# A change to a kernel

A Trainium2 kernel in raw Bass. Each change is traced through the code before it is run; then its result is given, and at the end why.

## The inputs

From the reference program:

~~~python
kernel_name = 'mk_prb_d1_jaxref_r8_cb12b9'
~~~

The reference program's inputs, by name, type and shape:

~~~text
L0_attn_x: float32 [2, 1024, 128]
L0_attn_wq: float32 [128, 1024]
L0_attn_wk_down: float32 [128, 64]
L0_attn_wv_down: float32 [128, 64]
L0_attn_wk_up: float32 [32, 128]
L0_attn_wv_up: float32 [32, 128]
L0_attn_wo: float32 [1024, 128]
L0_ffn_Wqkv: float32 [6, 128, 3072]
L0_ffn_q_scale: float32 [6, 64]
L0_ffn_k_scale: float32 [6, 64]
L0_ffn_Wo: float32 [6, 1024, 128]
L0_ffn_ln_g: float32 [6, 128]
L0_ffn_ln_b: float32 [6, 128]
L0_ffn_W1: float32 [6, 128, 682]
L0_ffn_b1: float32 [6, 682]
L0_ffn_W2: float32 [6, 341, 128]
L0_ffn_b2: float32 [6, 128]
~~~

## The kernel

This version passes the check below. Parts that the changes do not touch are left out, as marked.

~~~python
from contextlib import ExitStack
import numpy as np
import concourse.bass as bass
from concourse import mybir
F32 = mybir.dt.float32
ALU = mybir.AluOpType
ACT = mybir.ActivationFunctionType
AXX = mybir.AxisListType.X
P = 128
B, T, D = 2, 1024, 128
NT = T // P
TILES = B * NT
# ... lines 13 to 15 left out
DEPTH, LH, LD, WIN = 6, 16, 64, 32
HALF = LD // 2
NG = LH // 4
NP = LH // 2
NW = P // WIN
QK_SCALE = 8.0
FF = int(D * 4 * 2 / 3)
FJ = [(0, 128), (128, 128), (256, FF - 256)]
CH = 512
NC = B * T // CH
CR = 8
NEG = -1.0e30
C_ID, C_CEN, C_CAUS, C_ONE, C_CAP, C_MEAN = 0, 128, 256, 384, 416, 416 + 64 * NT
C_N = C_MEAN + 1
(V_QA, V_QB, V_KA, V_KB, V_G, V_B, V_B1A, V_B1G, V_B2) = 0, 1, 2, 3, 4, 5, 6, 9, 12
V_N = 13
def shape_constants():
# ... lines 33 to 37 left out
    c[:, C_CAUS:C_CAUS + P] = np.where(i[None, :] <= i[:, None], 3.0e38, NEG)
# ... lines 39 to 41 left out
    for n in range(NT):
        ok = inside & ((i[:, None] >= WIN) | (k >= WIN)) if n == 0 else inside
        c[:, C_CAP + 64 * n:C_CAP + 64 * (n + 1)] = np.where(ok, 3.0e38, NEG)
# ... lines 45 to 56 left out
def build(nc, x, wq, wkd, wvd, wku, wvuT, wo, wqkv, lwo, w1, w2, par, cst_d, tab_d, out):
    ctx = ExitStack()
    with ctx:
# ... lines 60 to 64 left out
        parv = sb("parv", [P, V_N])
        scales = sb("scales", [P, 4])
        Wqkv = sb("Wqkv", [P, 3 * LH * LD])
        Wo = sb("Wo", [P, NP, D])
        W1 = sb("W1", [P, 2 * FF])
        W2 = sb("W2", [P, 3, D])
        tabs = sb("tabs", [P, 2, 2, 2, T])
        ident = cst[:, C_ID:C_ID + P]
# ... lines 73 to 76 left out
        X = sb("X", [P, B, T + 1])
# ... lines 78 to 80 left out
        kd = [arena[:, 4096 * i:4096 * (i + 1)].rearrange("p (j h t) -> p j h t", j=2 * NG, h=4)
# ... lines 82 to 84 left out
        vs = sb("vs", [P, 2, LH * LD])
        xs = sb("xs", [P, 2, P])
        qr = sb("qr", [P, 2 * NG, P])
        kr = sb("kr", [P, 2 * NG, P])
        sq = sb("sq", [P, 2, CH])
        swp = sb("swp", [P, 2, CH])
        ssc = sb("ssc", [P, 2 * P])
        rs = sb("rs", [P, 4, 2 * LH])
        rke = sb("rke", [P, NG, 4, HALF])
        rq8 = sb("rq8", [P, LH])
        prob = sb("prob", [P, 2, LH * 64])
        nmax = sb("nmax", [P, LH])
        den = sb("den", [P, LH])
        ptile = sb("ptile", [P, NP, P])
        osb = sb("osb", [P, LH, LD])
        otile = sb("otile", [P, NP, P])
        fs = sb("fs", [P, CH])
        xc = sb("xc", [P, CH])
        fsq = sb("fsq", [P, CH])
# ... lines 104 to 115 stand in the diff
        gpt = arena[:, 6144:10240].rearrange("p (h k t) -> p h k t", h=REP, k=NT)
        gwo = arena[:, 10240:11264].rearrange("p (h n) -> p h n", h=GH)
# ... lines 118 to 127 left out
        gst = ssc
        banks = ctx.enter_context(nc.psum_tensor("banks", [P, 8 * 512], F32))
        def bk(i):
            return banks[:, 512 * i:512 * i + 512]
        def two(i):
            return banks[:, 512 * i:512 * i + 1024]
        scores_ps = two(3).rearrange("p (h k) -> p h k", h=LH)
        outputs_ps = two(5).rearrange("p (h d) -> p h d", h=LH)
        counted = {
            "pe": ("ln_xT wvo_mm lq_mm lk_mm lkk_mm lvl_mm ls_mm lt_mm ly_mm lo_mm v_mm u_mm ss_mm qs_mm ssT_mm "
                   "rkb_mm s_mm pt_mm pv_mm ot_mm wo_mm f_mu f_rb f_var f_a f_g f_out_mm fin_mm").split(),
            "act": ("xs_cp x_init wvo_cp lx_cp lq_cp lkl_cp lvl_cp ls_exp lt_cp ly_cp v_cp u_sq s_exp pt_cp ot_cp ss_cp qs_cp rk_cp f_re f_xc "
                   "f_sq f_gl").split(),
            "dve": ("lo_add st_bn st_ag st_eps ln_x ls_cap ls_max ls_neg ls_rec ls_nrm u_c u_s rs_0 rs_n rs_f ss_cl rqT_cp k_nrm "
                   "s_cap s_max s_sum s_inv o_nrm wo_add zeroed_v f_cp f_eps f_xn f_aff f_h x_new "
# ... lines 143 to 146 left out
        def credit(eng, name):
            for n in counted[name]:
                eng.sem_inc(s[n], CR)
        c_in, w_in, ffw_in, qkvw_in, tab_in = (sem(n) for n in ("c_in", "w_in", "ffw_in", "qkvw_in", "tab_in"))
# ... lines 151 to 173 stand in the diff
        def groups(i):
            return (i + 4) // 4
# ... lines 176 to 179 left out
        def _(sp):
# ... lines 181 to 206 left out
            with sp.Fori(0, DEPTH) as layer:
                sp.wait_ge(s["x_new"], CR + layer * NC + NC)
# ... lines 209 to 215 stand in the diff
                        sp.wait_ge(s["k_nrm"], CR + G * 2 + 2)
                        for h in range(4):
                            sp.dma_start(kd[par_][32 * h:32 * h + 32, :, h, :], kr[32 * h:32 * h + 32, :, :]).then_inc(kd_in[par_], 16)
                        sp.wait_ge(s["pv_mm"], CR + G - 1)
                        sp.wait_ge(s["v_cp"], CR + G * 2 + 2)
                        for o in range(2):
                            r = 64 * o
                            src = vs[:, par_, 512 * o:512 * (o + 1)]
                            prev = vs[:, 1 - par_, 512 * o:512 * (o + 1)]
                            for w in range(NW):
                                sp.dma_start(vd[par_][r + 32:r + 64, w, o, :], src[32 * w:32 * w + 32, :]).then_inc(vd_in[par_], 16)
                                before = src[32 * w - 32:32 * w, :] if w else prev[96:128, :]
                                sp.dma_start(vd[par_][r:r + 32, w, o, :], before).then_inc(vd_in[par_], 16)
                slots(sp, layer, slot)
# ... lines 230 to 241 left out
        def _(pool):
            credit(pool, "pool")
            pool.memset(X[:, :, 0:1], 0.0).then_inc(s["zeroed"], 1)
# ... lines 245 to 247 left out
            def scale_tables(layer):
                pool.wait_ge(tab_in, layer * 144 + 144)
                for kind in range(2):
                    for fn in range(2):
                        for hf in range(2):
                            v = 2 * kind + hf
                            pool.tensor_tensor(tabs[:, kind, fn, hf, :], tabs[:, kind, fn, hf, :],
                                               scales[:, v:v + 1].to_broadcast([P, T]), ALU.mult).then_inc(s["tab_sc"], 1)
# ... lines 256 to 258 left out
            pool.wait_ge(s["lq_mm"], CR + B * KV * 8)
            pool.memset(ssc[:, :], 0.0).then_inc(s["zeroed"], 1)
# ... lines 261 to 267 stand in the diff
                        pool.wait_ge(s["u_s"], CR + G * 4 + u + 1)
                        dst = kr[:, 4 * u:4 * u + 4, :] if u < 2 else qr[:, 4 * (u - 2):4 * (u - 2) + 4, :]
                        pool.tensor_tensor(dst, dst, swp[:, u % 2, :].rearrange("p (j t) -> p j t", j=4),
                                           ALU.add).then_inc(s["u_rot"], 1)
                    if a:
                        add(0)
                        add(1)
                    if b:
                        sm3 = prob[:, 1 - par_, :].rearrange("p (i h k) -> p i h k", i=2, h=LH // 2)
                        for i in range(2):
                            pool.wait_ge(s["s_max"], CR + G * 2 - 1 + i)
                            m = nmax[:, 8 * i:8 * i + 8].rearrange("p (h o) -> p h o", o=1).to_broadcast([P, LH // 2, 64])
                            pool.tensor_tensor(sm3[:, i, :, :], sm3[:, i, :, :], m, ALU.subtract).then_inc(s["s_sub"], 1)
                        pool.wait_ge(s["rqT_cp"], CR + G)
                        for i in range(2):
                            pool.wait_ge(s["s_sub"], CR + G * 2 - 1 + i)
                            r = rq8[:, 8 * i:8 * i + 8].rearrange("p (h o) -> p h o", o=1).to_broadcast([P, LH // 2, 64])
                            pool.tensor_tensor(sm3[:, i, :, :], sm3[:, i, :, :], r, ALU.mult).then_inc(s["s_rq"], 1)
                    if a:
                        add(2)
                        add(3)
                slots(pool, layer, slot)
                scale_tables(layer + 1)
        @block.scalar
        def _(act):
            credit(act, "act")
            for g4 in range(TILES // 4):
                act.wait_ge(s["ln_xT"], CR + g4 + 1)
                b, t0 = divmod(4 * g4, NT)
                ins = act.activation(X[:, b, 1 + P * t0:1 + P * (t0 + 4)], bk(g4 % 2), ACT.Copy)
# ... lines 298 to 300 left out
            with act.Fori(0, B * KV) as it:
# ... lines 302 to 316 left out
                def exps(j):
# ... lines 318 to 321 left out
                    act.activation(gp[:, j % 2, 0:n], two(2 * (j % 2))[:, 0:n], ACT.Exp, bias=gst[:, 8 + j % 2:9 + j % 2],
# ... lines 323 to 347 left out
            def shift(layer, n, par_):
                act.wait_ge(s["x_new"], CR + layer * NC + n // 4 + 1)
                act.wait_ge(s["u_mm"], CR + (layer * TILES + n) * 4 - 4)
# ... lines 351 to 357 stand in the diff
                        square(G, 0)
                        square(G, 1)
                    if c:
                        for i in range(2):
# ... lines 362 to 367 stand in the diff
                        act.wait_ge(s["rs_n"], CR + (layer * (TILES + 1) + n + 1) * 11)
                        act.activation(rke[:, :, :, :].rearrange("p g h r -> p (g h) r"),
                                       rs[:, 2, LH:2 * LH].rearrange("p (h o) -> p h o", o=1).to_broadcast([P, LH, HALF]),
                                       ACT.Copy).then_inc(s["rk_cp"], 1)
                        act.wait_ge(vd_in[1 - par_], CR + (GK + par_) * 256)
                        for i in range(2):
                            act.wait_ge(s["v_mm"], CR + G * 2 + i + 1)
                            act.activation(vs[:, par_, 512 * i:512 * (i + 1)], bk(i), ACT.Copy).then_inc(s["v_cp"], 1)
                        if more:
                            shift(layer, n + 1, 1 - par_)
                        square(G, 2)
# ... lines 379 to 392 stand in the diff
                        act.wait_ge(s["qs_mm"], CR + G * 2 + u - 1)
                    else:
                        act.wait_ge(s["ss_mm"], CR + G * 2 + u - 1)
                    act.activation(sq[:, u % 2, :], bk(u % 2), ACT.Square).then_inc(s["u_sq"], 1)
                def ln_square(c):
                    F = layer * NC + c
                    act.wait_ge(s["f_mu"], CR + F + 1)
                    act.wait_ge(s["f_xn"], CR + F)
# ... lines 401 to 420 stand in the diff
                        ln_square(c + 2)
        @block.vector
        def _(dve):
            credit(dve, "dve")
            def rsqrt(w, n, name, count):
                x, h, y, q = (w[:, k, 0:n] for k in range(4))
                dve.tensor_scalar(h, x, -0.5, None, ALU.mult).then_inc(s[name], 1)
                dve.tensor_scalar(y.bitcast(mybir.dt.int32), x.bitcast(mybir.dt.int32), -0.5, float(0x5F3759DF),
                                  ALU.mult, ALU.add).then_inc(s[name], 1)
                for k in range(3):
                    dve.wait_ge(s[name], count + 3 * k + 2)
                    dve.tensor_tensor(q, y, y, ALU.mult).then_inc(s[name], 1)
                    dve.wait_ge(s[name], count + 3 * k + 3)
                    dve.tensor_tensor(q, q, h, ALU.mult).then_inc(s[name], 1)
                    dve.wait_ge(s[name], count + 3 * k + 4)
                    dve.scalar_tensor_tensor(y, q, 1.5, y, ALU.add, ALU.mult).then_inc(s[name], 1)
                dve.wait_ge(s[name], count + 11)
# ... lines 438 to 446 left out
            dve.tensor_scalar(rs[:, 0, 0:TILES], ag[:, :, 1], 1e-5, None, ALU.add).then_inc(s["st_eps"], 1)
            dve.wait_ge(s["st_eps"], CR + 1)
            rsqrt(rs, TILES, "rs_0", CR)
            xln = prob[:, :, :].rearrange("p a (t d) -> p (a t) d", d=D)
            for t in range(TILES):
                dve.tensor_scalar(xln[:, t, :], res[:, t, :], ag[:, t, 0:1], rs[:, 2, t:t + 1], ALU.subtract, ALU.mult)\
                   .then_inc(s["ln_x"], 1)
            dve.wait_ge(s["x_init"], CR + TILES // 4)
            dve.sem_inc(s["x_new"], NC)
            def add_out(it, i):
# ... lines 457 to 459 left out
                dve.tensor_tensor(r, bk(7)[:, 0:D], r, ALU.add).then_inc(s["lo_add"], 1)
# ... lines 461 to 492 left out
            with dve.Fori(0, DEPTH) as layer:
                dve.wait_ge(s["tab_sc"], CR + layer * 8 + 8)
                def rotate(G, GK, n, par_, u):
# ... lines 496 to 498 left out
                    if u < 2:
                        dve.wait_ge(kd_in[1 - par_], CR + (GK + par_) * 64)
                        dst = kr[:, 4 * u:4 * u + 4, :]
# ... lines 502 to 508 left out
                    dve.wait_ge(s["u_rot"], CR + G * 4 + u - 1)
                    sw = swp[:, u % 2, :].rearrange("p (g a t) -> p g a t", g=2, a=2)[:, :, ::-1, :]
# ... lines 511 to 517 stand in the diff
                    if a:
                        rotate(G, GK, n, par_, 0)
                        rotate(G, GK, n, par_, 1)
                    if d:
                        dve.wait_ge(s["wo_mm"], CR + G - 2)
                        at = column(n - 3) + 1
                        dve.tensor_tensor(X1f[:, bass.ds(at, P)], bk(7)[:, 0:P], Xf[:, bass.ds(at, P)], ALU.add)\
                           .then_inc(s["wo_add"], 1)
                    if c:
                        dve.wait_ge(s["s_exp"], CR + G - 1)
# ... lines 528 to 533 stand in the diff
                        dve.wait_ge(s["rk_cp"], CR + G)
# ... lines 535 to 540 stand in the diff
                        dve.wait_ge(s["s_rq"], CR + G * 2 - 2)
                        dve.tensor_scalar(rq8[:, :], rs[:, 2, 0:LH], QK_SCALE, None, ALU.mult).then_inc(s["rqT_cp"], 1)
                        cap = cst[:, bass.ds(((n - 1) % NT) * 64 + C_CAP, 64)]
                        dve.wait_ge(s["pt_mm"], CR + G * 2 - 4)
                        for i in range(2):
                            dve.wait_ge(s["s_mm"], CR + G * 2 - 1 + i)
                            dve.tensor_tensor(sm3[:, i, :, :], bk(3 + i).rearrange("p (h k) -> p h k", h=LH // 2),
                                              cap.rearrange("p (o k) -> p o k", o=1).to_broadcast([P, LH // 2, 64]),
# ... lines 549 to 553 left out
                    if a:
                        dve.wait_ge(s["rkb_mm"], CR + G + 1)
                        dve.wait_ge(s["u_rot"], CR + G * 4 + 2)
                        rk = bk(2).rearrange("p (g o t) -> p g o t", g=NG, o=1)
                        for i in range(2):
                            k4 = kr[:, 4 * i:4 * i + 4, :].rearrange("p (g a) t -> p g a t", g=2)
                            dve.tensor_tensor(k4, rk[:, 2 * i:2 * i + 2, :, :].to_broadcast([P, 2, 2, P]), k4, ALU.mult)\
                               .then_inc(s["k_nrm"], 1)
                    if c:
                        dve.wait_ge(s["pv_mm"], CR + G - 1)
                        dve.wait_ge(s["s_inv"], CR + G - 1)
                        dve.tensor_tensor(osb[:, :, :], outputs_ps,
                                          den[:, :].rearrange("p (h o) -> p h o", o=1).to_broadcast([P, LH, LD]),
                                          ALU.mult).then_inc(s["o_nrm"], 1)
# ... lines 568 to 573 stand in the diff
                    dve.wait_ge(s["wo_add"], CR + layer * TILES + (c + 1) * CH // P)
                    dve.wait_ge(s["f_mu"], CR + F)
                    dve.tensor_copy(fs[0:64, :], X1[0:64, b, 1 + t0:1 + t0 + CH]).then_inc(s["f_cp"], 1)
                    dve.tensor_copy(fs[64:128, :], X1[64:128, b, t0:t0 + CH]).then_inc(s["f_cp"], 1)
                def variance(c):
# ... lines 579 to 587 stand in the diff
                    dve.tensor_tensor(xn[:, :], rstd_ps(c), xc[:, :], ALU.mult).then_inc(s["f_xn"], 1)
                    dve.wait_ge(s["f_xn"], CR + F + 1)
                    dve.tensor_scalar(xn[:, :], xn[:, :], parv[:, V_G:V_G + 1], parv[:, V_B:V_B + 1], ALU.mult, ALU.add)\
                       .then_inc(s["f_aff"], 1)
                def gated(c, j):
                    F = layer * NC + c
                    m = FJ[j][1]
                    dve.wait_ge(s["f_a"], CR + F * 3 + j + 1)
                    dve.wait_ge(s["f_gl"], CR + F * 3 + j + 1)
# ... lines 597 to 629 stand in the diff
                dve.tensor_tensor(r4, bk(g4 % 2).rearrange("p (t d) -> p t d", t=4), r4, ALU.add).then_inc(s["fin_add"], 1)
        @block.tensor
        def _(pe):
            credit(pe, "pe")
            def mm(o, l, r, start=True, stop=True):
                return pe.matmul(o, l, r, start=start, stop=stop)
            pe.wait_ge(c_in, 16)
            xln = prob[:, :, :].rearrange("p a (t d) -> p (a t) d", d=D)
            for g4 in range(TILES // 4):
# ... lines 639 to 641 left out
                for k in range(4):
                    ins = pe.transpose(bk(g4 % 2)[:, P * k:P * k + P], xln[:, 4 * g4 + k, :], ident)
                ins.then_inc(s["ln_xT"], 1)
            pe.wait_ge(lat_w, 48)
            for kv in range(KV):
                for h in range(REP):
                    ins = mm(bk(2)[32 * h:32 * h + 32, D * kv:D * kv + D], gwvu, gwo[:, kv * REP + h, :])
                ins.then_inc(s["wvo_mm"], 1)
            with pe.Fori(0, B * KV) as it:
# ... lines 651 to 654 left out
                for i in range(8):
                    if i >= 2:
                        pe.wait_ge(s["lq_cp"], CR + it * 8 + i - 1)
                    mm(bk(i % 2), gwq[:, P * (i // 2):P * (i // 2) + P], gx[:, 512 * (i % 2):512 * (i % 2) + 512])\
                        .then_inc(s["lq_mm"], 1)
                for i in range(2):
                    ins = mm(bk(2 + i)[0:LAT, :], gwk, gx[:, 512 * i:512 * (i + 1)])
# ... lines 662 to 664 left out
                for i in range(2):
                    ins = mm(bk(4 + i), gwku, gkl[:, 512 * i:512 * (i + 1)])
                ins.then_inc(s["lkk_mm"], 1)
                pe.wait_ge(s["ly_cp"], CR + it * NT)
                for t in range(NT):
                    ins = mm(bk(6)[:, LAT * t:LAT * t + LAT], gx[:, P * t:P * t + P], gwv)
# ... lines 671 to 673 left out
                def scores(j):
# ... lines 675 to 678 left out
                    for k in range(0, n, 512):
                        w = min(512, n - k)
                        ins = mm(two(2 * (j % 2))[:, k:k + w], gq[:, h, P * i:P * i + P], gk[:, k:k + w])
                    ins.then_inc(s["ls_mm"], 1)
                def finish(j):
                    i, h = bodies[j]
                    pe.wait_ge(s["ls_nrm"], CR + it * len(bodies) + j + 1)
                    for g in range(groups(i)):
                        k = done_groups(j) + g
                        if k >= 2:
                            pe.wait_ge(s["lt_cp"], CR + it * NTR + k - 1)
                        for q in range(min(4, i + 1 - 4 * g)):
                            kb = 4 * g + q
                            ins = pe.transpose(bk(4 + k % 2)[:, P * q:P * q + P], gp[:, j % 2, P * kb:P * kb + P], ident)
                        ins.then_inc(s["lt_mm"], 1)
                def outputs(i):
# ... lines 695 to 697 left out
                    for kb in range(i + 1):
                        for hh in range(REP):
                            ins = mm(bk(6)[32 * hh:32 * hh + 32, 256:256 + P], gvl[:, kb, :], gpt[:, hh, kb, :],
                                     kb == 0, kb == i)
                    ins.then_inc(s["ly_mm"], 1)
                def project(i):
                    pe.wait_ge(s["ly_cp"], CR + it * NT + i + 1)
                    pe.wait_ge(s["lo_add"], CR + it * NT + i)
                    mm(bk(7)[:, 0:D], gy, gvo[:, bass.ds(it % KV, 1), :].rearrange("p a n -> p (a n)")).then_inc(s["lo_mm"], 1)
                scores(0)
                scores(1)
                for j in range(len(bodies)):
# ... lines 710 to 714 left out
                    finish(j)
# ... lines 716 to 721 left out
            with pe.Fori(0, DEPTH) as layer:
                def unit(G, par_, u):
# ... lines 724 to 727 left out
                    first = (2 * NG if u < 2 else 0) + 4 * (u % 2)
                    for j in range(4):
                        w = Wqkv[:, (first + j) * P:(first + j + 1) * P]
                        ins = mm(bk(u % 2)[:, P * j:P * j + P], w, xs[:, par_, :])
                    ins.then_inc(s["u_mm"], 1)
                def square_sums(G, u, into, name):
                    pe.wait_ge(s["u_sq"], CR + G * 4 + u + 1)
                    for gg in range(2):
                        g = 2 * (u % 2) + gg
                        for a_ in range(2):
                            ins = mm(into[32 * g:32 * g + 32, :], ones4,
                                     sq[:, u % 2, P * (2 * gg + a_):P * (2 * gg + a_ + 1)], a_ == 0, a_ == 1)
                    ins.then_inc(s[name], 1)
                def score_half(q, i):
                    for g in range(2 * i, 2 * i + 2):
                        half = bk(3 + i)[:, 256 * (g % 2):256 * (g % 2) + 256].rearrange("p (h k) -> p h k", h=4)
                        for a_ in range(2):
                            j = 2 * g + a_
                            for w in range(NW):
                                o = half[32 * w:32 * w + 32, :, :]
                                l = qr[:, j, 32 * w:32 * w + 32]
                                if w:
                                    ins = mm(o, l, kd[q][:, j, :, 32 * w - 32:32 * w + 32], a_ == 0, a_ == 1)
                                else:
                                    pe.matmul(o[:, :, 0:32], l, kd[1 - q][:, j, :, 96:128], start=a_ == 0,
                                              stop=a_ == 1, skip_group_check=True)
# ... lines 754 to 760 stand in the diff
                        pe.wait_ge(s["xs_cp"], CR + G * 2 + 2)
                        unit(G, par_, 0)
                        unit(G, par_, 1)
                    if d:
                        pe.wait_ge(s["ot_cp"], CR + (G - 2) * 2)
                        for k in range(NP):
                            ins = mm(bk(7)[:, 0:P], Wo[:, k, :], otile[:, k, :], k == 0, k == NP - 1)
                        ins.then_inc(s["wo_mm"], 1)
                    if c:
                        pe.wait_ge(s["s_exp"], CR + G - 1)
                        pe.wait_ge(s["ot_cp"], CR + G * 2 - 4)
                        for i in range(2):
                            for k in range(4):
# ... lines 774 to 779 stand in the diff
                        square_sums(G, 1, bk(2)[:, P:2 * P], "ss_mm")
                    if b:
# ... lines 782 to 784 left out
                        score_half(1 - par_, 0)
                    if a or b:
                        pe.wait_ge(s["qs_cp"], CR + G)
                        if a:
                            pe.wait_ge(s["ss_cp"], CR + G + 1)
                        pe.transpose(bk(2)[:, 0:P], ssc[:, 0:P], ident)
                        pe.transpose(bk(2)[:, P:2 * P], ssc[:, P:2 * P], ident).then_inc(s["ssT_mm"], 1)
                    if b:
                        score_half(1 - par_, 1)
                    if a:
                        for i in range(2):
                            pe.wait_ge(s["u_s"], CR + G * 4 + 1 + i)
                            mm(bk(i), xs[:, par_, :], Wqkv[:, 2048 + 512 * i:2048 + 512 * (i + 1)]).then_inc(s["v_mm"], 1)
                        pe.wait_ge(s["rk_cp"], CR + G + 1)
                        for g in range(NG):
                            ins = pe.transpose(bk(2)[:, P * g:P * g + P], rke[:, g, :, :].rearrange("p h r -> p (h r)"), ident)
                        ins.then_inc(s["rkb_mm"], 1)
                    if c:
                        pe.wait_ge(vd_in[par_], CR + GK * 256)
                        for i in range(2):
                            pe.wait_ge(s["pt_cp"], CR + (G - 2) * 2 + i + 1)
                            for k in range(4):
                                for w in range(NW):
                                    pr = 4 * i + k
                                    rhs = vd[par_][:, w, :, 64 * pr:64 * pr + 64]
                                    ins = mm(bk(5 + i)[32 * w:32 * w + 32, P * k:P * k + P].rearrange("p (o d) -> p o d", o=2),
                                             ptile[:, pr, 32 * w:32 * w + 32], rhs)
                        ins.then_inc(s["pv_mm"], 1)
                    if a:
                        unit(G, par_, 2)
# ... lines 815 to 820 stand in the diff
                    for i in range(2):
                        if a and i:
                            square_sums(G, 3, bk(7)[:, 0:P], "qs_mm")
                            pe.wait_ge(s["qs_cp"], CR + G + 1)
                        if c:
                            for k in range(4):
                                pr = 4 * i + k
# ... lines 828 to 833 stand in the diff
                    pe.wait_ge(s["f_cp"], CR + F * 2 + 2)
                    if c == 0:
                        pe.wait_ge(s["u_s"], CR + (layer + 1) * TILES * 4)
                    else:
                        pe.wait_ge(s["f_sq"], CR + F)
                    mm(centred_ps(c), centre, fs[:, :]).then_inc(s["f_mu"], 1)
                def var(c):
                    F = layer * NC + c
                    pe.wait_ge(s["f_sq"], CR + F + 1)
                    pe.wait_ge(s["f_xn"], CR + F)
                    for k in range(4):
                        ins = mm(rstd_ps(c)[:, k:k + 1], fsq[:, P * k:P * k + P], meanw)
                    ins.then_inc(s["f_var"], 1)
                def rstd_rows(c):
                    F = layer * NC + c
                    pe.wait_ge(s["f_re"], CR + F + 1)
                    for k in range(4):
                        ins = pe.transpose(rstd_ps(c)[:, P * k:P * k + P], fre[:, k, :], ident)
                    ins.then_inc(s["f_rb"], 1)
                def up(c, j):
                    F = layer * NC + c
                    j0, m = FJ[j]
                    pe.wait_ge(s["f_aff"], CR + F + 1)
# ... lines 857 to 894 stand in the diff
                    pe.wait_ge(s["fin_add"], CR + g4 - 1)
                b, t0 = divmod(4 * g4, NT)
                for k in range(4):
                    ins = pe.transpose(bk(g4 % 2)[:, P * k:P * k + P], X[:, b, 1 + P * (t0 + k):1 + P * (t0 + k + 1)], ident)
                ins.then_inc(s["fin_mm"], 1)
_OUT = ("out_0_dram", (B, T, D))
def kernel(L0_attn_x, L0_attn_wq, L0_attn_wk_down, L0_attn_wv_down, L0_attn_wk_up, L0_attn_wv_up, L0_attn_wo,
# ... lines 902 to 906 left out
    w = a(L0_ffn_Wqkv).reshape(DEPTH, D, 3, NG, 4, 2, HALF)
    qk = w[:, :, 0:2].transpose(0, 1, 2, 3, 5, 4, 6).reshape(DEPTH, D, -1)
    v = a(L0_ffn_Wqkv)[:, :, 2 * LH * LD:].reshape(DEPTH, D, NP, 2, LD).transpose(0, 1, 3, 2, 4).reshape(DEPTH, D, -1)
# ... lines 910 to 915 left out
    par[:, :, V_G], par[:, :, V_B], par[:, :, V_B2] = a(L0_ffn_ln_g), a(L0_ffn_ln_b), a(L0_ffn_b2)
    for j, (j0, m) in enumerate(FJ):
        par[:, 0:m, V_B1A + j] = a(L0_ffn_b1)[:, j0:j0 + m]
        par[:, 0:m, V_B1G + j] = a(L0_ffn_b1)[:, FF + j0:FF + j0 + m]
    cst, tabs = shape_constants()
    ins = {
        "x": a(L0_attn_x),
        "wq": a(L0_attn_wq).reshape(D, KV, REP * GD).transpose(1, 0, 2),
        "wkd": a(L0_attn_wk_down).reshape(D, KV, LAT).transpose(1, 0, 2),
        "wvd": a(L0_attn_wv_down).reshape(D, KV, LAT).transpose(1, 0, 2),
        "wku": a(L0_attn_wk_up),
# ... lines 927 to 946 left out
~~~

## The check

Each version is built for the chip and then run in the instruction-level simulator with its race detector on. The run must end, and the outputs must be finite and agree with the reference within bounds. A version can fail by a data race, a semaphore race, a deadlock, NaN or inf, wrong values, a read of memory that it has not written, or a refusal by the build. The simulator fills memory that was never written with NaN and refuses most reads of bytes that still belong to an earlier tile.

## Change 1, to the kernel above

~~~diff
--- before.py
+++ after.py
@@ -104,12 +104,8 @@
         fr = sb("fr", [P, 4, NT])
         fre = sb("fre", [P, 4, P])
         xn = sb("xn", [P, CH])
-        gl = [ptile[:, 0:4, :].rearrange("p a b -> p (a b)"),
-              ptile[:, 4:8, :].rearrange("p a b -> p (a b)"),
-              osb[:, 0:8, :].rearrange("p a b -> p (a b)")]
-        hb = [otile[:, 0:4, :].rearrange("p a b -> p (a b)"),
-              otile[:, 4:8, :].rearrange("p a b -> p (a b)"),
-              osb[:, 8:16, :].rearrange("p a b -> p (a b)")]
+        gl = [sq[:, 0, :], sq[:, 1, :], kr[:, 0:4, :].rearrange("p a b -> p (a b)")]
+        hb = [swp[:, 0, :], swp[:, 1, :], kr[:, 4:8, :].rearrange("p a b -> p (a b)")]
         gq = arena[:, 0:4096].rearrange("p (h t) -> p h t", h=REP)
         gk = arena[:, 4096:5120]
         gx = arena[:, 5120:6144]
@@ -151,23 +147,26 @@
         xl_in, lat_w, lat_wq, out_in = (sem(n) for n in ("xl_in", "lat_w", "lat_wq", "out_in"))
         kd_in, vd_in = [sem("kd_in0"), sem("kd_in1")], [sem("vd_in0"), sem("vd_in1")]
         block = ctx.enter_context(nc.Block())
-        def slots(eng, layer, slot, after=lambda n: None):
+        def slots(eng, layer, slot, after=lambda n, where: None):
+            def steps(n):
+                return lambda where: after(n, where)
             def flags(n):
-                return n < TILES, 1 <= n <= TILES, 2 <= n <= TILES + 1, n >= 3, n + 1 < TILES
+                return n < TILES, 1 <= n <= TILES, 2 <= n <= TILES + 1, n >= 3, n + 1 < TILES, steps(n)
             for n in range(4):
                 slot(layer, n // 2, n % 2, *flags(n))
             with eng.Fori(2, TILES // 2 - 1) as k:
-                slot(layer, k, 0, True, True, True, True, True)
-                slot(layer, k, 1, True, True, True, True, True)
+                slot(layer, k, 0, True, True, True, True, True, lambda where: None)
+                slot(layer, k, 1, True, True, True, True, True, lambda where: None)
             for n in range(TILES - 2, TILES + 3):
                 slot(layer, n // 2, n % 2, *flags(n))
-                after(n)
         def column(n):
             return n * P + n // NT
         def centred_ps(c):
-            return bk(2) if c else bk(0)
+            return bk((0, 4, 2, 2)[c])
         def rstd_ps(c):
-            return bk(7) if c else bk(1)
+            return bk((1, 1, 7, 7)[c])
+        def out_ps(c):
+            return bk((2, 5, 6, 5)[c])
         Xf = X[:, :, :].rearrange("p b t -> p (b t)")
         X1f = X1[:, :, :].rearrange("p b t -> p (b t)")
         bodies = [(i, h) for i in range(NT) for h in range(REP)]
@@ -209,7 +208,7 @@
                 sp.dma_start(parv[:, :], par[bass.ds(layer, 1), :, :].rearrange("a p n -> p (a n)")).then_inc(w_in, 16)
                 sp.dma_start(W1[:, :], w1[bass.ds(layer, 1), :, :].rearrange("a p n -> p (a n)")).then_inc(ffw_in, 16)
                 sp.dma_start(W2[:, :, :], w2[bass.ds(layer, 1), :, :, :].rearrange("a p k n -> p (a k) n")).then_inc(ffw_in, 16)
-                def slot(layer, k, par_, a, b, c, d, more):
+                def slot(layer, k, par_, a, b, c, d, more, step):
                     n = k * 2 + par_
                     G, GK = layer * TILES + n, layer * (TILES // 2) + k
                     if a:
@@ -261,7 +260,7 @@
             for i in range(2):
                 pool.memset(arena[:, 4096 * i:4096 * (i + 1)], 0.0).then_inc(s["zeroed"], 1)
             with pool.Fori(0, DEPTH) as layer:
-                def slot(layer, k, par_, a, b, c, d, more):
+                def slot(layer, k, par_, a, b, c, d, more, step):
                     n = k * 2 + par_
                     G, GK = layer * TILES + n, layer * (TILES // 2) + k
                     def add(u):
@@ -351,7 +350,7 @@
                 act.activation(xs[0:64, par_, :], Xf[0:64, bass.ds(column(n) + 1, P)], ACT.Copy).then_inc(s["xs_cp"], 1)
                 act.activation(xs[64:128, par_, :], Xf[64:128, bass.ds(column(n), P)], ACT.Copy).then_inc(s["xs_cp"], 1)
             with act.Fori(0, DEPTH) as layer:
-                def slot(layer, k, par_, a, b, c, d, more):
+                def slot(layer, k, par_, a, b, c, d, more, step):
                     n = k * 2 + par_
                     G, GK = layer * TILES + n, layer * (TILES // 2) + k
                     if a:
@@ -362,6 +361,7 @@
                             act.wait_ge(s["pt_mm"], CR + (G - 2) * 2 + i + 1)
                             act.activation(ptile[:, 4 * i:4 * i + 4, :], bk(5 + i).rearrange("p (k t) -> p k t", k=4),
                                            ACT.Copy).then_inc(s["pt_cp"], 1)
+                    step("mid")
                     if a:
                         act.wait_ge(s["ss_mm"], CR + G * 2 + 2)
                         act.activation(ssc[:, P:2 * P], bk(2)[:, P:2 * P], ACT.Copy).then_inc(s["ss_cp"], 1)
@@ -379,14 +379,20 @@
                         square(G, 3)
                         act.wait_ge(s["qs_mm"], CR + G * 2 + 2)
                         act.activation(ssc[:, 0:P], bk(7)[:, 0:P], ACT.Copy).then_inc(s["qs_cp"], 1)
-                    if b:
+                    def exponentials():
                         act.wait_ge(s["s_rq"], CR + G * 2)
                         act.activation(prob[:, 1 - par_, :], prob[:, 1 - par_, :], ACT.Exp).then_inc(s["s_exp"], 1)
+                    if b and a:
+                        exponentials()
+                    step("late")
                     if c:
                         for i in range(2):
                             act.wait_ge(s["ot_mm"], CR + (G - 2) * 2 + i + 1)
                             act.activation(otile[:, 4 * i:4 * i + 4, :], bk(5 + 2 * i).rearrange("p (k t) -> p k t", k=4),
                                            ACT.Copy).then_inc(s["ot_cp"], 1)
+                    if b and not a:
+                        exponentials()
+                    step("end")
                 def square(G, u):
                     act.wait_ge(s["u_mm"], CR + G * 4 + u + 1)
                     if u < 2:
@@ -401,20 +407,38 @@
                     act.activation(xc[:, :], centred_ps(c), ACT.Copy).then_inc(s["f_xc"], 1)
                     act.activation(fsq[:, :], centred_ps(c), ACT.Square).then_inc(s["f_sq"], 1)
                 def spread_rstd(c):
-                    act.wait_ge(s["rs_f"], CR + (layer * NC + c + 1) * 11)
-                    act.activation(fre[:, :, :], fr[:, 2, 0:4].rearrange("p (t o) -> p t o", o=1).to_broadcast([P, 4, P]),
+                    if c:
+                        act.wait_ge(s["rs_f"], CR + (layer * (NC - 1) + c) * 11)
+                        rstd = fr[:, 2, 0:4]
+                    else:
+                        act.wait_ge(s["rs_n"], CR + (layer + 1) * (TILES + 1) * 11)
+                        rstd = rs[:, 2, LH:LH + 4]
+                    act.activation(fre[:, :, :], rstd.rearrange("p (t o) -> p t o", o=1).to_broadcast([P, 4, P]),
                                    ACT.Copy).then_inc(s["f_re"], 1)
+                def gelu(c, j):
+                    F, m = layer * NC + c, FJ[j][1]
+                    act.wait_ge(s["f_g"], CR + F * 3 + j + 1)
+                    act.wait_ge(s["f_h"], CR + F * 3 + j - 2)
+                    act.activation(gl[j][0:m, :], bk(3 + j % 2)[0:m, :], ACT.Gelu,
+                                   bias=parv[0:m, V_B1G + j:V_B1G + j + 1]).then_inc(s["f_gl"], 1)
+                def early(n, where):
+                    if (n, where) == (TILES - 1, "end"):
+                        ln_square(0)
+                    if (n, where) == (TILES, "mid"):
+                        spread_rstd(0)
+                    if (n, where) == (TILES, "end"):
+                        gelu(0, 0)
+                    if (n, where) == (TILES + 1, "mid"):
+                        gelu(0, 1)
+                    if (n, where) == (TILES + 1, "late"):
+                        gelu(0, 2)
+                        ln_square(1)
                 shift(layer, 0, 0)
-                slots(act, layer, slot, lambda n: {TILES - 1: lambda: ln_square(0), TILES: lambda: spread_rstd(0)}
-                      .get(n, lambda: None)())
-                ln_square(1)
+                slots(act, layer, slot, early)
                 for c in range(NC):
-                    F = layer * NC + c
-                    for j, (_, m) in enumerate(FJ):
-                        act.wait_ge(s["f_g"], CR + F * 3 + j + 1)
-                        act.wait_ge(s["f_h"], CR + F * 3 + j - 2)
-                        act.activation(gl[j][0:m, :], bk(3 + j % 2)[0:m, :], ACT.Gelu,
-                                       bias=parv[0:m, V_B1G + j:V_B1G + j + 1]).then_inc(s["f_gl"], 1)
+                    if c:
+                        for j in range(3):
+                            gelu(c, j)
                     if c + 1 < NC:
                         spread_rstd(c + 1)
                     if c + 2 < NC:
@@ -511,7 +535,7 @@
                     for g in range(2):
                         ins = dve.tensor_tensor(sw[:, g, :, :], src[:, g, :, :], tb[:, 1, :, :], ALU.mult)
                     ins.then_inc(s["u_s"], 1)
-                def slot(layer, k, par_, a, b, c, d, more):
+                def slot(layer, k, par_, a, b, c, d, more, step):
                     n = k * 2 + par_
                     G, GK = layer * TILES + n, layer * (TILES // 2) + k
                     sm3 = prob[:, 1 - par_, :].rearrange("p (i h k) -> p i h k", i=2, h=LH // 2)
@@ -528,6 +552,7 @@
                         dve.reduce_sum(den[:, :], prob[:, par_, :].rearrange("p (h k) -> p h k", h=LH), AXX).then_inc(s["s_sum"], 1)
                         dve.wait_ge(s["s_sum"], CR + G - 1)
                         dve.reciprocal(den[:, :], den[:, :]).then_inc(s["s_inv"], 1)
+                    step("mid")
                     if a or b:
                         N = layer * (TILES + 1) + n
                         dve.wait_ge(s["ssT_mm"], CR + N + 1)
@@ -535,6 +560,7 @@
                         dve.tensor_scalar(rs[:, 0, :].rearrange("p (g h) -> p g h", g=2 * NG),
                                           bk(2)[:, 0:2 * P].rearrange("p (g h) -> p g h", g=2 * NG)[:, :, 0:4], 1e-24, None,
                                           ALU.max).then_inc(s["ss_cl"], 1)
+                        step("norms")
                         dve.wait_ge(s["ss_cl"], CR + N + 1)
                         rsqrt(rs, 2 * LH, "rs_n", CR + N * 11)
                     if b:
@@ -568,6 +594,7 @@
                     if a:
                         rotate(G, GK, n, par_, 2)
                         rotate(G, GK, n, par_, 3)
+                    step("end")
                 def shifted(c):
                     F = layer * NC + c
                     b, t0 = divmod(c * CH, T)
@@ -579,9 +606,11 @@
                     F = layer * NC + c
                     dve.wait_ge(s["f_var"], CR + F + 1)
                     dve.wait_ge(s["f_re"], CR + F)
-                    dve.tensor_scalar(fr[:, 0, 0:4], rstd_ps(c)[:, 0:4], 1e-5, None, ALU.add).then_inc(s["f_eps"], 1)
+                    to = fr[:, 0, 0:4] if c else rs[:, 0, LH:LH + 4]
+                    dve.tensor_scalar(to, rstd_ps(c)[:, 0:4], 1e-5, None, ALU.add).then_inc(s["f_eps"], 1)
                     dve.wait_ge(s["f_eps"], CR + F + 1)
-                    rsqrt(fr, 4, "rs_f", CR + F * 11)
+                    if c:
+                        rsqrt(fr, 4, "rs_f", CR + (layer * (NC - 1) + c - 1) * 11)
                 def affine(c):
                     F = layer * NC + c
                     dve.wait_ge(s["f_rb"], CR + F + 1)
@@ -597,33 +626,42 @@
                     dve.wait_ge(s["f_out_mm"], CR + F)
                     dve.scalar_tensor_tensor(hb[j][0:m, :], bk(j % 2)[0:m, :], parv[0:m, V_B1A + j:V_B1A + j + 1],
                                              gl[j][0:m, :], ALU.add, ALU.mult).then_inc(s["f_h"], 1)
-                def between(n):
-                    if n == TILES - 2:
-                        shifted(0)
-                    if n == TILES:
-                        variance(0)
-                    if n == TILES + 1:
-                        dve.wait_ge(w_in, layer * 16 + 16)
-                        affine(0)
-                        shifted(1)
-                slots(dve, layer, slot, between)
-                for c in range(NC):
+                def finish(c):
                     F = layer * NC + c
-                    more = c + 1 < NC
-                    gated(c, 0)
-                    if more:
-                        variance(c + 1)
-                    gated(c, 1)
-                    gated(c, 2)
-                    if c + 2 < NC:
-                        shifted(c + 2)
-                    if more:
-                        affine(c + 1)
                     b, t0 = divmod(c * CH, T)
                     dve.wait_ge(s["f_out_mm"], CR + F + 1)
                     dve.wait_ge(s["xs_cp"], CR + (layer + 1) * TILES * 2)
-                    dve.scalar_tensor_tensor(X[:, b, 1 + t0:1 + t0 + CH], bk(5 + c % 2), parv[:, V_B2:V_B2 + 1],
+                    dve.scalar_tensor_tensor(X[:, b, 1 + t0:1 + t0 + CH], out_ps(c), parv[:, V_B2:V_B2 + 1],
                                              X1[:, b, 1 + t0:1 + t0 + CH], ALU.add, ALU.add).then_inc(s["x_new"], 1)
+                def early(n, where):
+                    if (n, where) == (TILES - 2, "end"):
+                        shifted(0)
+                    if (n, where) == (TILES, "mid"):
+                        shifted(1)
+                    if (n, where) == (TILES, "norms"):
+                        variance(0)
+                    if (n, where) == (TILES, "end"):
+                        dve.wait_ge(w_in, layer * 16 + 16)
+                        affine(0)
+                    if (n, where) == (TILES + 1, "mid"):
+                        gated(0, 0)
+                        gated(0, 1)
+                    if (n, where) == (TILES + 1, "end"):
+                        gated(0, 2)
+                        variance(1)
+                slots(dve, layer, slot, early)
+                for c in range(NC):
+                    if c:
+                        gated(c, 0)
+                        if c + 1 < NC:
+                            variance(c + 1)
+                        gated(c, 1)
+                        gated(c, 2)
+                    if c + 2 < NC:
+                        shifted(c + 2)
+                    if c + 1 < NC:
+                        affine(c + 1)
+                    finish(c)
             for g4 in range(TILES // 4):
                 dve.wait_ge(s["fin_mm"], CR + g4 + 1)
                 r4 = res[:, 4 * g4:4 * g4 + 4, :]
@@ -754,7 +792,7 @@
                                     ins = pe.matmul(o[:, :, 32:64], l, kd[q][:, j, :, 0:32], start=False,
                                                     stop=a_ == 1, skip_group_check=True)
                     ins.then_inc(s["s_mm"], 1)
-                def slot(layer, k, par_, a, b, c, d, more):
+                def slot(layer, k, par_, a, b, c, d, more, step):
                     n = k * 2 + par_
                     G, GK = layer * TILES + n, layer * (TILES // 2) + k
                     if a:
@@ -774,6 +812,7 @@
                                 ins = pe.transpose(bk(5 + i)[:, P * k:P * k + P],
                                                    prob[:, par_, P * (4 * i + k):P * (4 * i + k + 1)], ident)
                             ins.then_inc(s["pt_mm"], 1)
+                    step("mid")
                     if a:
                         pe.wait_ge(s["k_nrm"], CR + G * 2)
                         square_sums(G, 0, bk(2)[:, P:2 * P], "ss_mm")
@@ -815,6 +854,7 @@
                         unit(G, par_, 3)
                         pe.wait_ge(s["wo_add"], CR + G - 2)
                         square_sums(G, 2, bk(7)[:, 0:P], "qs_mm")
+                    step("late")
                     if c:
                         pe.wait_ge(s["o_nrm"], CR + G - 1)
                         pe.wait_ge(s["wo_add"], CR + G - 2)
@@ -828,6 +868,7 @@
                                 ins = pe.transpose(bk(5 + 2 * i)[:, P * k:P * k + P],
                                                    osb[:, 2 * pr:2 * pr + 2, :].rearrange("p a d -> p (a d)"), ident)
                             ins.then_inc(s["ot_mm"], 1)
+                    step("end")
                 pe.wait_ge(qkvw_in, layer * 32 + 32)
                 def mean(c):
                     F = layer * NC + c
@@ -857,38 +898,56 @@
                     pe.wait_ge(s["f_h"], CR + F * 3 + (j - 1 if j == 2 else 0))
                     mm(bk(3 + j % 2)[0:m, :], W1[:, FF + j0:FF + j0 + m], xn[:, :]).then_inc(s["f_g"], 1)
                     mm(bk(j % 2)[0:m, :], W1[:, j0:j0 + m], xn[:, :]).then_inc(s["f_a"], 1)
-                def between(n):
-                    if n == TILES - 1:
+                def down(c, steps):
+                    F = layer * NC + c
+                    if c >= 2:
+                        pe.wait_ge(s["x_new"], CR + NC + F - 1)
+                    for j in steps:
+                        j0, m = FJ[j]
+                        pe.wait_ge(s["f_h"], CR + F * 3 + j + 1)
+                        ins = mm(out_ps(c), W2[0:m, j, :], hb[j][0:m, :], j == 0, j == 2)
+                        if j == 2:
+                            ins.then_inc(s["f_out_mm"], 1)
+                def early(n, where):
+                    if (n, where) == (TILES - 1, "end"):
                         mean(0)
-                    if n == TILES:
+                    if (n, where) == (TILES, "mid"):
                         var(0)
-                    if n == TILES + 1:
+                    if (n, where) == (TILES, "late"):
                         rstd_rows(0)
-                slots(pe, layer, slot, between)
-                mean(1)
-                pe.wait_ge(ffw_in, layer * 32 + 32)
+                    if (n, where) == (TILES, "end"):
+                        pe.wait_ge(ffw_in, layer * 32 + 32)
+                        up(0, 0)
+                    if (n, where) == (TILES + 1, "mid"):
+                        up(0, 1)
+                    if (n, where) == (TILES + 1, "late"):
+                        up(0, 2)
+                        pe.wait_ge(s["f_gl"], CR + layer * NC * 3 + 2)
+                        mean(1)
+                    if (n, where) == (TILES + 1, "end"):
+                        down(0, range(3))
+                        var(1)
+                slots(pe, layer, slot, early)
                 for c in range(NC):
-                    F = layer * NC + c
-                    more = c + 1 < NC
-                    up(c, 0)
-                    if more:
+                    if c:
+                        up(c, 0)
+                        if c + 1 < NC:
+                            var(c + 1)
+                        up(c, 1)
+                        up(c, 2)
+                        if c == 1:
+                            pe.wait_ge(s["ot_cp"], CR + (layer + 1) * TILES * 2)
+                        down(c, range(2))
+                    if c + 1 < NC:
+                        rstd_rows(c + 1)
+                    if c:
+                        down(c, range(2, 3))
+                    if c + 2 < NC:
+                        if c == 0:
+                            pe.wait_ge(s["x_new"], CR + NC + layer * NC + 1)
+                        mean(c + 2)
                         if c == 0:
                             pe.wait_ge(s["wo_add"], CR + (layer + 1) * TILES)
-                        var(c + 1)
-                    up(c, 1)
-                    up(c, 2)
-                    if c == 0:
-                        pe.wait_ge(s["ot_cp"], CR + (layer + 1) * TILES * 2)
-                    if c >= 2:
-                        pe.wait_ge(s["x_new"], CR + NC + F - 1)
-                    for j, (j0, m) in enumerate(FJ):
-                        if j == 2 and more:
-                            rstd_rows(c + 1)
-                        pe.wait_ge(s["f_h"], CR + F * 3 + j + 1)
-                        ins = mm(bk(5 + c % 2), W2[0:m, j, :], hb[j][0:m, :], j == 0, j == 2)
-                    ins.then_inc(s["f_out_mm"], 1)
-                    if c + 2 < NC:
-                        mean(c + 2)
             pe.wait_ge(s["x_new"], CR + NC + DEPTH * NC)
             for g4 in range(TILES // 4):
                 if g4 >= 2:
~~~

### Trace

1. Hunks in order.
- `gl`, `hb` move from ptile/otile/osb to sq, swp and halves of kr.
- `slots` passes a `step` callback. `centred_ps` becomes banks 0,4,2,2, `rstd_ps` 1,1,7,7, `out_ps` 2,5,6,5.
- SP and Pool slots only gain the parameter.
- ACT: "mid", "late" and "end" steps; the exp follows the otile copies when a is false; `spread_rstd(0)` reads rs on `rs_n`; `gelu` is a helper; chunk 0 is issued inside slots 15 to 17.
- DVE: steps added; `variance(0)` writes `rs[:,0,LH:LH+4]`; the `rs_f` base changes; `gated(0,*)` moves into slot 17; `finish` is split off.
- PE: `down` is split off; `mean`, `var`, `rstd_rows` and `up` of chunk 0, and `mean(1)` and `var(1)`, move into the slots.

2. Names and shapes. `flags` returns six items, and `slot` takes a,b,c,d,more,step. The Fori calls pass five Trues and a lambda. SP and Pool use the default callback. TILES=16, NC=4. Slot 15 has a,b,c,d; 16 has b,c,d; 17 has c,d; 18 has d. Every new view is 512 columns: sq and swp are [P,2,CH], and `kr[:,0:4,:]` is 4*128. m is at most 128, and 85 for j=2. `gated` has one PSUM and one SBUF tensor input, which is legal.

3. Does gl in sq overwrite squares that PE still reads? `gelu(0,0)` follows ACT's slot 15 wait `qs_mm >= CR+G*2+2`, after the last square sums. In the other direction, the next layer's square waits `u_mm`. PE issues that unit after `down(3)`, which waits `f_h` for chunk 3, so the gl readers are done. Closed.

4. hb in swp: Pool's `add(2)` and `add(3)` of slot 15 read swp. DVE writes it at 17 "mid". The scores of slot 16 need qr, which those adds write, and DVE waits `s_mm` in slot 16. The PE wait before `score_half` lies in left-out lines 782 to 784, so that link is unseen. The same lines should hold the `kd_in` wait, which would order the DMA read of kr before `gelu(0,2)` through `f_g`. `gated` waits `f_out_mm >= CR+F` for the earlier hb reads by PE. At the next layer, DVE's rotate follows `finish(3)`, which waits `f_out_mm`, before it touches swp or kr.

5. The merged rsqrt. At slot 16, N=17*layer+16. ss_cl writes `rs[:,0,0:32]`, then "norms" overwrites columns 16:20 with variance+eps, then `rsqrt(rs, 32)` runs. Key norms are unneeded because a is false, and rq8 reads columns 0:16. The final count is CR+(17*layer+17)*11, equal to ACT's `(layer + 1) * (TILES + 1) * 11`.
Is ss_cl ordered before f_eps? Both are DVE writes, and no wait on `ss_cl` stands between them. The skill's ScalarE/VectorE FIFO statement gives issue order; its stale-data warning concerns a read after a write. The PSUM page says these queues are strict FIFO, and this later write consumes none of the earlier result. Both semaphores are waited before rsqrt reads. This stays the least certain point.

6. `rs_f` now has 11 per chunk for c=1..3. The DVE base is (3*layer+c-1)*11 and the ACT wait is (3*layer+c)*11. For layer 0, c=1: base 0, wait 11. For layer 1, c=1: base 33, wait 44. For layer 5, c=3: base 187, wait 198. These agree.

7. Slot 15 "end": PE `mean(0)` to bank 0 after `u_s` = 64(layer+1). ACT `ln_square(0)` follows on `f_mu`. `shifted(0)` was issued at slot 14 with wo_add at 12, and it needs 4.
Slot 16: PE `var(0)` writes bank 1 after f_sq; the scores and ssT follow. DVE does `shifted(1)` (wo_add 8, f_mu 1), then `variance(0)`. ACT spreads on `rs_n`, PE transposes at "late", the ot work follows, and DVE `affine(0)` meets `f_rb`. PE `up(0,0)` on f_aff writes banks 3 and 0; DVE's score reads precede affine. The moved exp waits for s_rq only; its consumers are in slot 17. No cycle appears.

8. Slot 17. PE waits ot_cp 30 (layer 0) and s_exp 16, both from ACT's slot 16. "mid": `up(0,1)` fills banks 4 and 1; bank 1's affine reader is finished by f_aff. ACT gelus 0,1, DVE gates 0 and 1. "late": `up(0,2)` waits f_h 1, refilling banks 3 and 0. Then `f_gl` 2 frees bank 4 for `mean(1)`. ACT does `gelu(0,2)` and `ln_square(1)`, whose f_xn 1 exists. PE ot_mm needs DVE's o_nrm; DVE needs pv_mm, issued before "late". "end": DVE `gated(0,2)`, PE `down(0)` to bank 2, `var(1)` to bank 1 after f_h 3. DVE `variance(1)` waits f_var 2. All advance.

9. After the slots. PE `rstd_rows(1)` waits f_re 2, given by ACT on rs_f 11. DVE runs `shifted(2)`, `affine(1)`, `finish(0)`. PE waits x_new for finish(0) and only then puts `mean(2)` in bank 2, so bank 2 has no reader left. The `wo_add` 16 wait precedes `var(2)` in bank 7. DVE's `finish(0)` needs neither mean(2) nor f_mu 3, so no deadlock follows.

10. Chunk 1: banks 3, 0, 4, 1; `up(1,1)` overwrites bank 4 after f_aff 2, which implies ACT's read of bank 4. Bank 5 is used after ot_cp 32. `rstd_rows(2)` in bank 7 needs f_re 3: ACT finishes its three gelus, whose f_g come from ups already issued, then spreads. `mean(3)` reuses bank 2 after f_sq 3. Chunk 2: bank 6, last read by o_nrm or pt_cp. Chunk 3: bank 5 waits x_new for finish(1), from `CR + NC + F - 1`. Split `down` groups have no foreign write in their bank, so first_mm clears nothing live.

11. Single buffers. fre: `spread_rstd(1)` depends on f_var 2, issued after `rstd_rows(0)`. fsq and xc: `ln_square(c)` waits f_xn CR+F, behind f_rb. xn: `affine(c+1)` follows the last f_a of chunk c. fs: `shifted` waits f_mu. X: `finish` waits xs_cp for all tiles. parv is guarded by w_in before affine and, through f_aff and f_g, before gelu.

12. Weighing: banks, counts and buffer lifetimes close over a full layer and into the next. The riskiest new access is the f_eps write over part of ss_cl's output; same-queue order and the later waits on both, `dve.wait_ge(s["ss_cl"], CR + N + 1)` among them, close it. Some doubt remains there and on unseen lines 782 to 784. The forecast is a pass, with a data race as the main alternative.

Verdict before the run: it passes the check (chance of passing: 77 in 100).

### Result

The version failed with a data race.

~~~text
RaceCondition: Single-core race (core 0)
WRITE(rs) without proper synchronization with prior op WRITE(rs) which is DVE instruction #1351, but this WRITE is only synchronized with DVE instructions through #1347.
Prior Instruction I-3994 : DVE TensorScalarPtr wait:S[rk_cp]>=R[DVE_tmp_3949] out=[dt.float32@rs_set:[[128, 128], [1, 32]]] in=[dt.float32@banks_set+1024:[[4096, 128], [32, 8], [1, 4]], 0.000000000000000000000001] op0=AluOpType.max reverse0=False op1=AluOpType.bypass reverse1=False apply_transpose=False is_tensor_scalar_addr=False is_scalar_tensor_tensor=False is_tensor_tensor_scan=False negate_second_output=False  update:S[ss_cl]++1
Current Instruction I-3997 : DVE TensorScalarPtr wait:S[f_re]>=R[DVE_tmp_3833] out=[dt.float32@rs_set+16:[[128, 128], [1, 4]]] in=[dt.float32@banks_set+512:[[4096, 128], [1, 4]], 0.00001] op0=AluOpType.add reverse0=False op1=AluOpType.bypass reverse1=False apply_transpose=False is_tensor_scalar_addr=False is_scalar_tensor_tensor=False is_tensor_tensor_scan=False negate_second_output=False  update:S[f_eps]++1
~~~

## Trying a fix

Step 5 found the pair and dismissed it: I-3994 (`ss_cl`) writes 32 columns of `rs`; I-3997 (`f_eps`) rewrites four from offset 16, synchronized only through DVE #1347, not #1351. Queue order does not prove completion. The `ss_cl` wait must precede `step("norms")`; other new DVE writes show no such slip.

~~~diff
--- before.py
+++ after.py
@@ -561,6 +561,6 @@
                                           bk(2)[:, 0:2 * P].rearrange("p (g h) -> p g h", g=2 * NG)[:, :, 0:4], 1e-24, None,
                                           ALU.max).then_inc(s["ss_cl"], 1)
+                        dve.wait_ge(s["ss_cl"], CR + N + 1)
                         step("norms")
-                        dve.wait_ge(s["ss_cl"], CR + N + 1)
                         rsqrt(rs, 2 * LH, "rs_n", CR + N * 11)
                     if b:
~~~

The wait on `ss_cl` now stands before the `f_eps` write, so the earlier write has completed; `variance(0)` still waits on `f_eps` before `rsqrt`. No count changes, and `ss_cl` needs nothing from `variance(0)`, so no cycle is added. What remains is a second fault behind this one, most likely in the reuse of `swp` and `kr`, whose protection rests partly on left-out lines 782 to 784. A pass is likelier. Chance of passing: 84 in 100.

The patched version passed the check.

The run confirms that with the `ss_cl` wait first the check passes; a chip was not tried. The patch cures the fault by ordering the two writes. It gives up only their overlap, and the merged `rsqrt` stays. The same wait could stand in `variance(0)` as `CR + (layer + 1) * (TILES + 1)`. The forecast's worry over `swp` and `kr` rested partly on left-out lines 782 to 784, and those lines remain unread.

## Why change 1 failed

The rule comes from the race detector: two overlapping writes by DVE need a wait or an explicit drain between them, even on its one queue.

In slot n = TILES, `variance(0)` had only `f_var` and `f_re` before its write, and these signal PE and ACT work that does not depend on this slot's clamp. In the kernel before the change `variance(0)` wrote `fr[:, 0, 0:4]`, so the two writes never shared bytes and needed no order.

Whether a chip is harmed is unclear and was not run. The Trainium skill (VectorE: DVE Perf Modes) measures stale same-engine reads after writes, and says that an op which is not held starts earlier than the pipe's emptying. The PSUM page calls the queue strict FIFO, which gives the order of issue.

The trace in hindsight. Step 5 found the exact pair and asked "Is ss_cl ordered before f_eps?". It relied on strict FIFO and on "this later write consumes none of the earlier result", which took issue order for completion order.

Step 12 repeated the mistake: it let "the later waits on both" close the pair. In the failing version `dve.wait_ge(s["ss_cl"], CR + N + 1)` follows `step("norms")`, so it orders the clamp before `rsqrt`, not one write before the other. The patched version swaps these two lines.

The `rsqrt` helper was a printed hint: it waits on its own semaphore before each dependent step on this same engine. The semaphore counts in steps 5 and 6 recount correctly. The trace named no second fault, and the run of the patched version showed none.

To carry over. When a result is moved into a buffer that an earlier instruction of the same Vector queue has just written, compare the partitions and the column ranges and, where both overlap, require between the two writes a wait that implies the first has completed, or an explicit drain. A wait placed after both does not order the pair.
